# A change to a kernel

A Trainium2 kernel in Tile for eight cores. Each change is traced through the code before it is run; then its result is given, and at the end why.

## The inputs

From the reference program:

~~~python
kernel_name = 'mk_seq_preln_d1_jaxref_r8_b267dd'
~~~

The reference program's inputs, by name, type and shape, before any split over the cores:

~~~text
L0_attn_u: bfloat16 [4, 1024, 128]
L0_attn_nu_log: bfloat16 [64]
L0_attn_theta_log: bfloat16 [64]
L0_attn_gamma_log: bfloat16 [64]
L0_attn_B_re: bfloat16 [64, 128]
L0_attn_B_im: bfloat16 [64, 128]
L0_attn_C_re: bfloat16 [128, 64]
L0_attn_C_im: bfloat16 [128, 64]
L0_attn_D: bfloat16 [128, 128]
L0_ffn_ln1_w: bfloat16 [128]
L0_ffn_ln2_w: bfloat16 [128]
L0_ffn_wq: bfloat16 [128, 128]
L0_ffn_wk: bfloat16 [128, 128]
L0_ffn_wv: bfloat16 [128, 128]
L0_ffn_wo: bfloat16 [128, 128]
L0_ffn_gate_w: bfloat16 [8, 128]
L0_ffn_w1: bfloat16 [8, 256, 128]
L0_ffn_w2: bfloat16 [8, 128, 256]
L0_ffn_w3: bfloat16 [8, 256, 128]
~~~

## The kernel

This version passes the check below.

~~~python
import math
from concourse import mybir, bass
import concourse.tile as tile
dt = mybir.dt
AF = mybir.ActivationFunctionType
ALU = mybir.AluOpType
F32, F32R, F16, BF = dt.float32, dt.float32r, dt.float16, dt.bfloat16
EPS = 1e-5
MAGIC = 12582912.0
def input_shard_spec():
    return {"L0_attn_u": (("core_a", "core_b"), None, None)}
SCALE = 8.0 ** -0.5
CROW = -141.5
ZLO, ZHI = 1e-27, 1e36
def kernel(tc, ins, outs):
    nc = tc.nc
    out = outs[0]
    g = lambda n: ins[n]
    from contextlib import ExitStack
    X = mybir.AxisListType.X
    with ExitStack() as es:
        cp = es.enter_context(tc.sbuf_pool(name="cp", bufs=1))
        wp = es.enter_context(tc.sbuf_pool(name="wp", bufs=2))
        ppool = es.enter_context(tc.sbuf_pool(name="pp", bufs=12))
        psS = es.enter_context(tc.psum_pool(name="psS", bufs=2))
        psM = es.enter_context(tc.psum_pool(name="psM", bufs=3))
        psO = es.enter_context(tc.psum_pool(name="psO", bufs=1))
        V, A, G, T = nc.vector, nc.scalar, nc.gpsimd, nc.tensor
        hv = V.partition_id() % 2
        ht = T.partition_id() % 2
        hg = G.partition_id() % 2
        ut = cp.tile([128, 8, 128], BF, name="ut")
        uv = g("L0_attn_u").rearrange("o (t p) f -> (o p) t f", p=128)
        prow = cp.tile([1, 2, 128], BF, name="prow")
        prow2 = cp.tile([16, 128], BF, name="prow2")
        brow = cp.tile([128, 128], BF, name="brow")
        cst = cp.tile([128, 3, 64], BF, name="cst")
        drow = cp.tile([128, 128], BF, name="drow")
        arow = cp.tile([128, 4, 128], BF, name="arow")
        idf = cp.tile([128, 128], F32, name="idf")
        V.memset(idf[:], 0.0)
        G.affine_select(out=idf[:], in_=idf[:], compare_op=ALU.not_equal, fill=1.0, base=0,
                        pattern=[[-1, 128]], channel_multiplier=1)
        nhalf = cp.tile([128, 8], F32, name="nhalf")
        G.memset(nhalf[:], -0.5)
        def twice(row):
            return row.rearrange("p (a n) -> p a n", a=2)
        def vec2(n):
            return g("L0_attn_" + n)[:].unsqueeze(0).unsqueeze(1).to_broadcast([1, 2, 64])
        dmy = cp.tile([128, 2], F32, name="dmy")
        V.memset(dmy[:], 0.5)
        A.activation(dmy[:, 1:2], dmy[:, 0:1], AF.Exp)
        nc.sync.dma_start(out=twice(prow[:, 0, :]), in_=vec2("theta_log"))
        nc.sync.dma_start(out=ut[:, 0:2, :], in_=uv[:, 0:2, :])
        nc.sync.dma_start(out=twice(prow[:, 1, :]), in_=vec2("nu_log"))
        A.dma_start(out=brow[0:64, :], in_=g("L0_attn_B_re")[:])
        A.dma_start(out=brow[64:128, :], in_=g("L0_attn_B_im")[:])
        G.dma_start(out=twice(prow2[10:11, :]), in_=vec2("gamma_log"))
        G.dma_start(out=prow2[0:1, :], in_=g("L0_ffn_ln1_w")[:].unsqueeze(0))
        G.dma_start(out=prow2[1:2, :], in_=g("L0_ffn_ln2_w")[:].unsqueeze(0))
        G.dma_start(out=prow2[2:10, :], in_=g("L0_ffn_gate_w")[:])
        A.dma_start(out=cst[:, 0, :], in_=g("L0_attn_C_re")[:])
        A.dma_start(out=cst[:, 1, :], in_=g("L0_attn_C_im")[:])
        nc.sync.dma_start(out=drow[:], in_=g("L0_attn_D")[:])
        for i, n in enumerate(("wk", "wq", "wv")):
            nc.sync.dma_start(out=arow[:, i, :], in_=g("L0_ffn_" + n)[:])
        for k in range(1, 4):
            nc.sync.dma_start(out=ut[:, 2 * k:2 * k + 2, :], in_=uv[:, 2 * k:2 * k + 2, :])
        nc.sync.dma_start(out=arow[:, 3, :], in_=g("L0_ffn_wo")[:])
        w1T = cp.tile([128, 2048], BF, name="w1T")
        w3T = cp.tile([128, 2048], BF, name="w3T")
        w2T = cp.tile([128, 2, 1024], BF, name="w2T")
        nc.sync.dma_start_transpose(out=w1T[:], in_=g("L0_ffn_w1").rearrange("e i h -> (e i) h"))
        nc.sync.dma_start_transpose(out=w3T[:], in_=g("L0_ffn_w3").rearrange("e i h -> (e i) h"))
        nc.sync.dma_start_transpose(out=w2T[:], in_=g("L0_ffn_w2").rearrange("e h i -> (e h) i"))
        tio = cp.tile([128, 257], F32, name="tio")
        G.iota(tio[:], pattern=[[1, 257]], base=0, channel_multiplier=0, allow_small_or_imprecise_dtypes=True)
        wx = cp.tile([128, 2, 2, 128], F32R, name="wx")
        G.memset(wx[:].rearrange("p i u (h c) -> p i u h c", h=2)[:, :, :, :, 56:64].bitcast(F32), 0.0)
        io8 = cp.tile([128, 8], F32, name="io8")
        G.iota(io8[:], pattern=[[1, 8]], base=0, channel_multiplier=0, allow_small_or_imprecise_dtypes=True)
        ebase = cp.tile([128, 1], F32, name="ebase")
        G.memset(ebase[:], math.e)
        ones = cp.tile([128, 1], F32, name="ones")
        G.memset(ones[:], 1.0)
        zer = cp.tile([1, 512], BF, name="zer")
        V9 = cp.tile([128, 8, 16, 9], F16, name="V9")
        idb = cp.tile([128, 128], BF, name="idb")
        sgn = cp.tile([128, 2], F32, name="sgn")
        sgn2 = cp.tile([128, 2], F32, name="sgn2")
        swp = cp.tile([128, 128], F32, name="swp")
        ck = cp.tile([128, 3], F32, name="ck")
        mk = cp.tile([128, 8], F32, name="mk")
        c4 = cp.tile([128, 8], F32, name="c4")
        idh2 = idf[:].rearrange("p (h r) -> p r h", h=2)
        def consts_a():
            V.memset(sgn[0:64, 0:1], 1.0)
            V.memset(sgn[64:128, 0:1], -1.0)
            V.memset(sgn[0:64, 1:2], -1.0)
            V.memset(sgn[64:128, 1:2], 1.0)
            V.memset(sgn2[:, 0:1], 1.0)
            V.tensor_copy(sgn2[:, 1:2], sgn[:, 0:1])
            V.tensor_copy(idb[:], idf[:])
        def consts_b():
            V.tensor_copy(swp[:].rearrange("p (a b) -> p a b", a=2)[:, 0, :], idf[:, 64:128])
            V.tensor_copy(swp[:].rearrange("p (a b) -> p a b", a=2)[:, 1, :], idf[:, 0:64])
            V.tensor_reduce(ck[:, 0:1], idh2[:, 56, :], X, ALU.add)
            V.tensor_scalar(ck[:, 1:2], ck[:, 0:1], CROW, None, ALU.mult)
            V.tensor_reduce(ck[:, 2:3], idh2[:, 32:56, :], mybir.AxisListType.XY, ALU.add)
            V.tensor_tensor(ck[:, 2:3], ck[:, 0:1], ck[:, 2:3], ALU.subtract)
            V.tensor_reduce(mk[:].rearrange("p (h x) -> p h x", h=2),
                            idf[:].rearrange("p (h b x d) -> p h x b d", h=2, b=2, x=4), mybir.AxisListType.XY, ALU.add)
            V.tensor_tensor(c4[:].rearrange("p (h x) -> p h x", h=2),
                            idf[:].rearrange("p (h c) -> p h c", h=2)[:, :, 56:57].to_broadcast([128, 2, 4]),
                            mk[:].rearrange("p (h x) -> p h x", h=2), ALU.max)
            V.tensor_copy(mk[:], c4[:])
        ep = cp.tile([128, 4], F32, name="ep")
        rr = cp.tile([128, 1], F32, name="rr")
        fq = cp.tile([128, 2], F32, name="fq")
        ph = cp.tile([128, 2, 257], F32, name="ph")
        rn = cp.tile([128, 2, 257], F32, name="rn")
        tab = cp.tile([128, 2, 257], F32, name="tab")
        lnf = cp.tile([128, 2], F32, name="lnf")
        gT = cp.tile([128, 8], F32R, name="gT")
        bT = cp.tile([128, 2, 128], F32R, name="bT")
        def params():
            pp = psM.tile([128, 4], BF, name="pp", tag="m")
            T.transpose(pp[:, 0:1], prow[:, 0, :], idb[0:1, 0:1])
            A.activation(ep[:, 1:2], pp[:, 0:1], AF.Exp)
            V.tensor_scalar(fq[:], sgn2[:], ep[:, 1:2], 1.0 / (2 * math.pi), ALU.mult, ALU.mult)
            V.tensor_scalar(ph[:, 0, :], tio[:], fq[:, 0:1], 0.25, ALU.mult, ALU.add)
            V.tensor_scalar(ph[:, 1, :], tio[:], fq[:, 1:2], None, ALU.mult)
        def params_r():
            V.tensor_scalar(rn[:], ph[:], MAGIC, -MAGIC, ALU.add, ALU.add)
            V.tensor_tensor(ph[:], ph[:], rn[:], ALU.subtract)
            A.activation(tab[:], ph[:], AF.Sin, scale=6.2831850)
        def params_n():
            pn = psM.tile([128, 4], BF, name="pn", tag="m")
            T.transpose(pn[:, 0:1], prow[:, 1, :], idb[0:1, 0:1])
            A.activation(ep[:, 0:1], pn[:, 0:1], AF.Exp)
            A.activation(rr[:], ep[:, 0:1], AF.Exp, scale=-1.0)
            A.activation(dmy[:, 1:2], rr[:], AF.Sin)
        def params_b():
            pb = psM.tile([128, 128], BF, name="pb", tag="m")
            T.transpose(pb[:], brow[:], idb[:])
            A.copy(bT[:, 0, :], pb[:])
            A.copy(bT[:, 1, 0:64], pb[:, 64:128])
            A.copy(bT[:, 1, 64:128], pb[:, 0:64])
        def params_c():
            pp2 = psM.tile([128, 12], BF, name="pp2", tag="m")
            T.transpose(pp2[:, 0:11], prow2[0:11, :], idb[0:11, 0:11])
            V.tensor_copy(ep[:, 3:4], pp2[:, 10:11])
            G.tensor_tensor(ep[:, 2:3], ebase[:], ep[:, 3:4], ALU.pow)
            V.tensor_scalar(lnf[:, 0:1], pp2[:, 0:1], (1.0 + EPS) ** -0.5, None, ALU.mult)
            V.tensor_copy(lnf[:, 1:2], pp2[:, 1:2])
            V.tensor_copy(gT[:], pp2[:, 2:10])
        wc = cp.tile([128, 2, 128], F32R, name="wc")
        gsg = cp.tile([128, 2], F32, name="gsg")
        dT = cp.tile([128, 128], F32R, name="dT")
        rot = cp.tile([128, 128], F32, name="rot")
        wvo = cp.tile([128, 2, 128], F32R, name="wvo")
        def late_weights():
            pd = psM.tile([128, 128], BF, name="pd", tag="m")
            T.transpose(pd[:], drow[:], idb[:])
            A.copy(dT[:], pd[:])
            for i in range(2):
                pq_ = psM.tile([128, 128], BF, name="pq_", tag="m")
                T.transpose(pq_[:], arow[:, i, :], idb[:])
                pq2 = pq_[:].rearrange("p (u h c) -> p u h c", u=2, h=2)
                wx2 = wx[:, i].rearrange("p u (h c) -> p u h c", h=2)
                A.copy(wx2[:, :, :, 0:32], pq2)
                A.copy(wx2[:, :, :, 32:56], pq2[:, :, :, 0:24])
            pv_ = psM.tile([128, 2, 128], BF, name="pv_", tag="m")
            for i in range(2):
                T.transpose(pv_[:, i, :], arow[:, 2 + i, :], idb[:])
            A.copy(wvo[:], pv_[:])
        def late_wc():
            pc = psM.tile([128, 2, 128], BF, name="pc", tag="m")
            for i in range(2):
                T.transpose(pc[:, i, :], cst[:, i:i + 2, :].rearrange("p a b -> p (a b)"), idb[:])
            V.tensor_tensor(gsg[:], ep[:, 2:3].to_broadcast([128, 2]), sgn[:], ALU.mult)
            for i in range(2):
                A.activation(wc[:, i, :], pc[:, i, :], AF.Copy, scale=gsg[:, i:i + 1])
        x1 = cp.tile([128, 8, 128], F32, name="x1")
        mv1 = cp.tile([128, 8, 2], F32, name="mv1")
        rs1 = cp.tile([128, 8], F32, name="rs1")
        mv2 = cp.tile([128, 8, 2], F32, name="mv2")
        ra2 = cp.tile([128, 2, 8], F32, name="ra2")
        KT = cp.tile([128, 2, 1024], F16, name="KT")
        Qx = [cp.tile([128, 2, 8, 128], F16, name=f"Qx{j}") for j in range(4)]
        wown = [cp.tile([128, 128], F32, name=f"wown{j}") for j in range(4)]
        def stats(dst, src, tag):
            st = wp.tile([128, 6], F32, name="st", tag=tag)
            V.bn_stats(st[:], src)
            V.bn_aggr(dst, st[:])
        def rsq(dst, src, eps, n):
            ve = wp.tile([128, 8], F32, name="ve")
            V.tensor_scalar(ve[:, 0:n], src, eps, None, ALU.add)
            G.tensor_tensor(dst, ve[:, 0:n], nhalf[:, 0:n], ALU.pow)
        ylast = [None]
        def after(inst, ref):
            if ref is not None:
                tc.add_manual_dep(inst.ins, ref.ins.name,
                                  mybir.DependencyInfo(mybir.DependencyClass.NoSync, mybir.DependencyReason.DATA),
                                  reason="order")
        marks = {}
        zk, pv, mm, ms, yy, xx, po, wT = {}, {}, {}, {}, {}, {}, {}, {}
        def norm_u(k):
            q2 = slice(2 * k, 2 * k + 2)
            for t in (2 * k, 2 * k + 1):
                st = wp.tile([128, 6], F32, name="st", tag="st1")
                b = V.bn_stats(st[:], ut[:, t, :])
                after(b, marks.get(k - 1))
                V.bn_aggr(mv1[:, t, :], st[:])
            rsq(rs1[:, q2], mv1[:, q2, 1], EPS, 2)
        zt = {}
        def norm_z(k):
            z = wp.tile([128, 2, 128], F32, name="z")
            for s in range(2):
                t = 2 * k + s
                V.tensor_scalar(z[:, s, :], ut[:, t, :], mv1[:, t, 0:1], rs1[:, t:t + 1],
                                                   ALU.subtract, ALU.mult)
            zt[k] = z
        def proj_u(k):
            z = zt[k]
            pz = psM.tile([128, 256], F32, name="pz", tag="m")
            for s in range(2):
                T.transpose(pz[:, s * 128:s * 128 + 128], z[:, s, :], idf[:])
            zk[k] = wp.tile([128, 256], F32R, name="zk")
            if k == 0:
                A.copy(zk[k][:], pz[:])
                pv[k] = psS.tile([128, 2, 256], F32, name="pv0", tag="S")
            else:
                V.tensor_copy(zk[k][:], pz[:])
                pv[k] = psM.tile([128, 2, 256], F32, name="pv", tag="m")
            for i in range(2):
                T.matmul(pv[k][:, i, :], bT[:, i, :], zk[k][:], start=True, stop=True)
        def modulate(k):
            mm[k] = wp.tile([128, 2, 256], F32, name="mm")
            mi = V.tensor_tensor(mm[k][:], pv[k][:], tab[:, :, 0:256], ALU.mult)
            if k:
                marks[k] = mi
            ms[k] = wp.tile([128, 256], F32, name="ms")
            (V if k == 0 else G).tensor_tensor(ms[k][:], mm[k][:, 0, :], mm[k][:, 1, :], ALU.add)
        def scan(k):
            yy[k] = wp.tile([128, 256], F32, name="y")
            if k == 0:
                init = 0.0
            else:
                pi = psM.tile([128, 1], F32, name="pi", tag="m")
                T.matmul(pi[:], rot[:], yy[k - 1][:, 255:256], start=True, stop=True)
                ini = wp.tile([128, 1], F32, name="ini")
                V.tensor_copy(ini[:], pi[:])
                init = ini[:]
            V.tensor_tensor_scan(yy[k][:], rr[:].to_broadcast([128, 256]), ms[k][:], init, ALU.mult, ALU.add)
            xx[k] = wp.tile([128, 2, 256], F32R, name="xx")
            V.tensor_tensor(xx[k][:], tab[:, :, 0:256], yy[k][:].unsqueeze(1).to_broadcast([128, 2, 256]), ALU.mult)
        def out_x(k):
            q2 = slice(2 * k, 2 * k + 2)
            po = psM.tile([128, 2, 128], F32, name="po", tag="m")
            for s in range(2):
                T.matmul(po[:, s, :], zk[k][:, 128 * s:128 * s + 128], dT[:], start=(s == 0), stop=False,
                         skip_group_check=True)
            for s in range(2):
                c = slice(128 * s, 128 * s + 128)
                T.matmul(po[:, s, :], xx[k][:, 0, c], wc[:, 0, :], start=False, stop=False, skip_group_check=True)
                T.matmul(po[:, s, :], xx[k][:, 1, c], wc[:, 1, :], start=False, stop=(s == 1), skip_group_check=True)
            xi = V.tensor_tensor(x1[:, q2, :], po[:], ut[:, q2, :], ALU.add)
            if k == 0:
                marks[0] = xi
            for t in (2 * k, 2 * k + 1):
                stats(mv2[:, t, :], x1[:, t, :], "st2")
            rsq(ra2[:, 1, q2], mv2[:, q2, 1], EPS * EPS / (1.0 + EPS), 2)
        def norm_x(k):
            wn = wp.tile([128, 2, 128], F32, name="wn")
            for s in range(2):
                t = 2 * k + s
                V.tensor_scalar(wn[:, s, :], x1[:, t, :], mv2[:, t, 0:1], ra2[:, 1, t:t + 1], ALU.subtract, ALU.mult)
            pw = psM.tile([128, 256], F32, name="pw", tag="m")
            for s in range(2):
                T.transpose(pw[:, s * 128:s * 128 + 128], wn[:, s, :], idf[:])
            wT[k] = wp.tile([128, 256], F32R, name="wT")
            V.tensor_scalar(wT[k][:], pw[:], lnf[:, 0:1], None, ALU.mult)
        def qkv(k):
            q2 = slice(2 * k, 2 * k + 2)
            w = wT[k]
            if k == 0:
                pqk = psS.tile([128, 2, 512], F32, name="pqk", tag="S")
                pq = pqk[:, 0, 0:256].rearrange("p (u q) -> p u q", u=2)
                pk = pqk[:, 1].rearrange("p (u q) -> p u q", u=2)
            else:
                pq = psM.tile([128, 2, 128], F32, name="pq", tag="m")
                pk = psM.tile([128, 2, 256], F32, name="pk", tag="m")
            for u in range(2):
                T.matmul(pq[:, u, :], wx[:, 1, u, :], w[:, bass.ds(ht * 128, 128)], start=True, stop=True)
            hq = wp.tile([128, 2, 128], F16, name="hq")
            V.tensor_scalar(hq[:], pq[:], ck[:, 1:2], None, ALU.add)
            q2t = wp.tile([128, 2, 128], F16, name="q2t")
            V.scalar_tensor_tensor(q2t[:], hq[:], ck[:, 2:3], pq[:], ALU.mult, ALU.add)
            for u in range(2):
                T.matmul(pk[:, u, :], wx[:, 0, u, :], w[:], start=True, stop=True)
            kd = KT[:, :, 256 * k:256 * k + 256]
            if k == 0:
                A.activation(kd, pk[:], AF.Identity, bias=ck[:, 0:1])
            else:
                V.tensor_scalar(kd, pk[:], ck[:, 0:1], None, ALU.add)
            for x in range(8):
                if k == 0 and x % 3 == 1:
                    A.activation(Qx[k][:, :, x, :], q2t[:], AF.Copy, scale=mk[:, x:x + 1])
                else:
                    V.tensor_scalar(Qx[k][:, :, x, :], q2t[:], mk[:, x:x + 1], None, ALU.mult)
            pvv = psM.tile([128, 2, 128], F32, name="pvv", tag="m")
            for s in range(2):
                T.matmul(pvv[:, s, :], w[:, s * 128:s * 128 + 128], wvo[:, 0, :], start=True, stop=True)
            V.tensor_copy(V9[:, q2, :, 0:8], pvv[:].rearrange("p s (h d) -> p s h d", d=8))
            if k == 0:
                V.tensor_scalar(rot[:], swp[:], tab[:, 1, 256:257], None, ALU.mult)
                V.scalar_tensor_tensor(rot[:], idf[:], tab[:, 0, 256:257], rot[:], ALU.mult, ALU.add)
        def wown_all():
            rsq(ra2[:, 0, :], mv2[:, :, 1], EPS, 8)
            for k in range(4):
                G.tensor_scalar(wown[k][:], x1[:, bass.ds(hg + 2 * k, 1), :].rearrange("p a f -> p (a f)"),
                                mv2[:, bass.ds(hg + 2 * k, 1), 0], ra2[:, 0, bass.ds(hg + 2 * k, 1)],
                                ALU.subtract, ALU.mult)
        O = {}
        cnt = [0] * 4
        lag = []
        def open_o(js):
            Ob = psO.tile([128, 3, 16, 9], F32, name="Ob", tag="O")
            n = len(js) * 144
            T.matmul(Ob[:].rearrange("p c h d -> p (c h d)")[:, 0:n], zer[:, 0:128], zer[:, 0:n],
                     start=True, stop=True, skip_group_check=True)
            for i, j in enumerate(js):
                O[j] = Ob[:, i]
        def unit(j, kt, u):
            S = psS.tile([128, 8, 128], F32, name="S", tag="S")
            for ii in range(2):
                T.matmul(S[:, 4 * ii:4 * ii + 4, :], KT[:, u, kt * 128:kt * 128 + 128],
                         Qx[j][:, u, 4 * ii:4 * ii + 4, :], start=True, stop=True)
            P = ppool.tile([128, 8, 128], BF, name="P")
            A.activation(P[:], S[:], AF.Exp, scale=SCALE)
            lag.append((j, kt, u, P))
            while len(lag) > 2:
                flush()
        def flush():
            j, kt, u, P = lag.pop(0)
            cnt[j] += 1
            for x in range(8):
                hd = 8 * u + x
                T.matmul(O[j][:, hd, :], P[:, x, :], V9[:, kt, hd, :],
                         start=False, stop=(cnt[j] == 16), skip_group_check=True)
        resA = cp.tile([128, 3, 128], BF, name="resA")
        resB = cp.tile([128, 128], BF, name="resB")
        evA = cp.tile([128, 8, 3, 128], BF, name="evA")
        evB = cp.tile([128, 8, 128], BF, name="evB")
        zall = cp.tile([128, 4, 16], F32, name="zall")
        on = [cp.tile([128, 16, 8], F32, name=f"on{j}") for j in range(4)]
        def evac(j):
            V.tensor_copy(zall[:, j, :], O[j][:, :, 8])
            rz = wp.tile([128, 16], F32, name="rz")
            V.reciprocal(rz[:], zall[:, j, :])
            V.tensor_tensor(on[j][:], O[j][:, :, 0:8], rz[:].unsqueeze(2).to_broadcast([128, 16, 8]), ALU.mult)
        def post(j):
            pt = psM.tile([128, 128], F32, name="pt", tag="m")
            T.transpose(pt[:], on[j][:].rearrange("p h d -> p (h d)"), idf[:])
            oT = wp.tile([128, 128], F32R, name="oT")
            V.tensor_copy(oT[:], pt[:])
            pa = psM.tile([128, 128], F32, name="pa", tag="m")
            T.matmul(pa[:], oT[:], wvo[:, 1, :], start=True, stop=True)
            h = wp.tile([128, 128], F32, name="h")
            V.tensor_tensor(h[:], pa[:], wown[j][:], ALU.add)
            yield
            mh = wp.tile([128, 2], F32, name="mh")
            stats(mh[:], h[:], "st3")
            mq = wp.tile([128, 1], F32, name="mq")
            V.scalar_tensor_tensor(mq[:], mh[:, 0:1], mh[:, 0:1], mh[:, 1:2], ALU.mult, ALU.add)
            rh = wp.tile([128, 1], F32, name="rh")
            rsq(rh[:], mq[:], EPS, 1)
            hn = wp.tile([128, 128], F32, name="hn")
            V.tensor_scalar(hn[:], h[:], rh[:], None, ALU.mult)
            yield
            ph_ = psM.tile([128, 128], F32, name="ph_", tag="m")
            T.transpose(ph_[:], hn[:], idf[:])
            hTr = wp.tile([128, 128], F32R, name="hTr")
            V.tensor_scalar(hTr[:], ph_[:], lnf[:, 1:2], None, ALU.mult)
            hT = wp.tile([128, 128], F16, name="hT")
            G.tensor_copy(hT[:], hTr[:].bitcast(F32))
            acc = wp.tile([128, 128], F32, name="acc")
            V.tensor_tensor(acc[:], h[:], x1[:, bass.ds(hv + 2 * j, 1), :].rearrange("p a f -> p (a f)"), ALU.add)
            yield
            pl = psM.tile([128, 8], F32, name="pl", tag="m")
            T.matmul(pl[:], hTr[:], gT[:], start=True, stop=True)
            lg = wp.tile([128, 8], F32, name="lg")
            V.tensor_copy(lg[:], pl[:])
            mx = wp.tile([128, 8], F32, name="mx")
            ix = wp.tile([128, 8], dt.uint32, name="ix")
            V.max(mx[:], lg[:])
            V.max_index(ix[:], mx[:], lg[:])
            ixf = wp.tile([128, 2], F32, name="ixf")
            V.tensor_copy(ixf[:], ix[:, 0:2])
            dd = wp.tile([128, 1], F32, name="dd")
            V.tensor_tensor(dd[:], mx[:, 1:2], mx[:, 0:1], ALU.subtract)
            ee = wp.tile([128, 1], F32, name="ee")
            G.tensor_tensor(ee[:], ebase[:], dd[:], ALU.pow)
            rw = wp.tile([128, 2], F32, name="rw")
            V.tensor_scalar(rw[:, 0:1], ee[:], 1.0, 2.0, ALU.add, ALU.mult)
            V.reciprocal(rw[:, 0:1], rw[:, 0:1])
            V.tensor_tensor(rw[:, 1:2], rw[:, 0:1], ee[:], ALU.mult)
            g0 = wp.tile([128, 8], F32, name="g0")
            V.tensor_scalar(g0[:], io8[:], ixf[:, 0:1], rw[:, 0:1], ALU.is_equal, ALU.mult)
            g1 = wp.tile([128, 8], F32, name="g1")
            V.tensor_scalar(g1[:], io8[:], ixf[:, 1:2], rw[:, 1:2], ALU.is_equal, ALU.mult)
            gt = wp.tile([128, 8], F32, name="gt")
            V.tensor_tensor(gt[:], g0[:], g1[:], ALU.add)
            yield
            dst = resA[:, j, :] if j < 3 else resB[:]
            hs, ths = {}, {}
            def up(pr, w, which):
                if j == 3:
                    if which == 0:
                        hs[pr, 2] = psS.tile([128, 2, 4, 128], F32, name="hp", tag="S")
                    hx = hs[pr, 2][:, which]
                else:
                    hx = psM.tile([128, 4, 128], F32, name="hx", tag="m")
                hs[pr, which] = hx
                for b in range(4):
                    e, hf = 2 * pr + b // 2, b % 2
                    ws = slice(e * 256 + hf * 128, e * 256 + hf * 128 + 128)
                    T.matmul(hx[:, b, :], w[:, ws], hT[:], start=True, stop=True)
            def act(pr):
                th = wp.tile([128, 4, 128], F16, name="th")
                A.activation(th[:], hs[pr, 0][:], AF.Tanh, scale=0.5)
                ths[pr] = th
            up(0, w1T, 0)
            up(0, w3T, 1)
            act(0)
            for pr in range(4):
                aa = wp.tile([128, 4, 128], F32, name="aa")
                V.scalar_tensor_tensor(aa[:], ths[pr][:], 1.0, hs[pr, 0][:], ALU.add, ALU.mult)
                if pr < 3:
                    up(pr + 1, w1T, 0)
                    act(pr + 1)
                hb = wp.tile([128, 4, 128], BF, name="hb")
                V.tensor_tensor(hb[:], aa[:], hs[pr, 1][:], ALU.mult)
                if pr < 3:
                    up(pr + 1, w3T, 1)
                Y = psM.tile([128, 2, 128], F32, name="Y", tag="m")
                for b in range(4):
                    e, hf = 2 * pr + b // 2, b % 2
                    T.matmul(Y[:, b // 2, :], hb[:, b, :], w2T[:, hf, e * 128:e * 128 + 128],
                             start=(hf == 0), stop=(hf == 1))
                for b in range(2):
                    e = 2 * pr + b
                    V.scalar_tensor_tensor(dst if e == 7 else acc[:], Y[:, b, :], gt[:, e:e + 1], acc[:],
                                           ALU.mult, ALU.add)
                yield
        def run(gen):
            for _ in gen:
                pass
        def safe_attention(j):
            for hd in range(16):
                S = psS.tile([128, 1024], F32, name="Sx", tag="S")
                for c in range(2):
                    T.matmul(S[:, 512 * c:512 * c + 512], Qx[j][:, hd // 8, hd % 8, :],
                             KT[:, hd // 8, 512 * c:512 * c + 512], start=True, stop=True)
                nm = wp.tile([128, 1], F32, name="nm")
                V.tensor_reduce(nm[:], S[:], X, ALU.max)
                V.tensor_scalar(nm[:], nm[:], -SCALE, None, ALU.mult)
                Px = ppool.tile([128, 8, 128], BF, name="Px", tag="P")
                A.activation(Px[:].rearrange("p a k -> p (a k)"), S[:], AF.Exp, bias=nm[:], scale=SCALE)
                pX = psM.tile([128, 8, 128], BF, name="pX", tag="m")
                for kt in range(8):
                    T.transpose(pX[:, kt, :], Px[:, kt, :], idb[:])
                Pt = ppool.tile([128, 8, 128], BF, name="Pt", tag="P")
                V.tensor_copy(Pt[:], pX[:])
                px = psM.tile([128, 9], F32, name="px", tag="m")
                for kt in range(8):
                    T.matmul(px[:], Pt[:, kt, :], V9[:, kt, hd, :], start=(kt == 0), stop=(kt == 7))
                rx = wp.tile([128, 1], F32, name="rx")
                V.reciprocal(rx[:], px[:, 8:9])
                V.tensor_scalar(on[j][:, hd, :], px[:, 0:8], rx[:], None, ALU.mult)
        def units(j, kts):
            for kt in kts:
                for u in range(2):
                    unit(j, kt, u)
        with tc.manual_schedule(engines={mybir.EngineType.DVE, mybir.EngineType.Pool}):
            consts_a()
            consts_b()
            norm_u(0)
            params()
            G.tensor_copy(cst[:, 2, :], cst[:, 0, :])
            norm_z(0)
            params_n()
            params_b()
            proj_u(0)
            params_r()
            params_c()
            modulate(0)
            G.memset(V9[:], 1.0)
            G.memset(zer[:], 0.0)
            late_wc()
            late_weights()
            A.activation(dmy[:, 1:2], tab[:, 0, 0:1], AF.Exp)
            scan(0)
            out_x(0)
            norm_x(0)
            qkv(0)
        open_o([0, 1, 2])
        norm_u(1)
        norm_z(1)
        proj_u(1)
        modulate(1)
        scan(1)
        out_x(1)
        norm_u(2)
        norm_z(2)
        proj_u(2)
        norm_x(1)
        modulate(2)
        qkv(1)
        scan(2)
        units(0, (0, 1))
        out_x(2)
        norm_u(3)
        norm_z(3)
        proj_u(3)
        norm_x(2)
        modulate(3)
        qkv(2)
        scan(3)
        units(0, (2, 3))
        out_x(3)
        norm_x(3)
        qkv(3)
        units(1, range(4))
        units(0, (4, 5))
        units(1, (4, 5))
        wown_all()
        G.tensor_copy(evA[:, 0, 0, 0:1], KT[:, 0, 1023:1024])
        G.tensor_copy(evB[:, 0, 0:1], KT[:, 0, 1023:1024])
        units(0, (6, 7))
        units(1, (6,))
        evac(0)
        run(post(0))
        units(1, (7,))
        units(2, (0,))
        evac(1)
        run(post(1))
        units(2, range(1, 8))
        while lag:
            flush()
        evac(2)
        run(post(2))
        open_o([3])
        units(3, range(8))
        while lag:
            flush()
        evac(3)
        gd = cp.tile([128, 64], F32, name="gd")
        zf = zall[:].rearrange("p a b -> p (a b)")
        gs = cp.tile([128, 1], F32, name="gs")
        V.tensor_scalar(gd[:], zf, ZLO, None, ALU.is_ge)
        V.scalar_tensor_tensor(gd[:], zf, ZHI, gd[:], ALU.is_le, ALU.mult)
        V.tensor_reduce(gs[:], gd[:], X, ALU.add)
        pg = psM.tile([1, 1], F32, name="pg", tag="m")
        T.matmul(pg[:], gs[:], ones[:], start=True, stop=True)
        flag = cp.tile([1, 1], dt.int32, name="flag")
        V.tensor_scalar(flag[:], pg[:], 64.0 * 128 - 0.5, None, ALU.is_lt)
        fv = nc.values_load(flag[0:1, 0:1], min_val=0, max_val=1)
        with tc.If(fv > 0, preferred_fallthrough_block=False):
            for j in range(4):
                safe_attention(j)
                if j < 3:
                    run(post(j))
        with tc.collective(replica_groups=[list(range(8))], shared_outs=[evA[:], evB[:]], sems=2) as cc:
            cc.remote_dma_broadcast_einops(evA[:].rearrange("p r j c -> p r (j c)"), resA[:].rearrange("p j c -> p (j c)"),
                                           remote_sem=cc.sems[0], repeat="R p f -> S p R f")
            run(post(3))
            cc.remote_dma_broadcast_einops(evB[:], resB[:], remote_sem=cc.sems[1], repeat="R p f -> S p R f")
            cc.wait_inc(cc.sems[0], 16, acquire=[evA[:]])
            ov = out.rearrange("b (j h p) c -> b h p j c", j=4, h=2)
            for r in range(8):
                nc.sync.dma_start(out=ov[r // 2, r % 2, :, 0:3], in_=evA[:, r])
            cc.wait_inc(cc.sems[1], 16, acquire=[evB[:]])
            ow = out.rearrange("b (j h p) c -> j p b h c", j=4, h=2)[3]
            ev = evB[:].rearrange("p (b h) c -> p b h c", h=2)
            for b in range(4):
                nc.sync.dma_start(out=ow[:, b], in_=ev[:, b])
~~~

## The check

Each version is built for the chip and then run in the instruction-level simulator with its race detector on. The run must end, and the outputs must be finite and agree with the reference within bounds. A version can fail by a data race, a semaphore race, a deadlock, NaN or inf, wrong values, a read of memory that it has not written, or a refusal by the build. The simulator fills memory that was never written with NaN and refuses most reads of bytes that still belong to an earlier tile. Tile gives a tile its slot at its first write; tiles of one tag take their slots in the order in which the code first writes them, while other ready work may be reordered; a deadlock over slots is found when the kernel is built. The race detector takes semaphore waits and drains, with what follows from them, as order. Queue order serves between TensorE's matmuls and transposes, except in the row-tile case below; on another engine it does not order a compute instruction's write after an earlier compute instruction's read, whatever the distance. It also counts as data races, when nothing orders them, two engines on one PSUM bank and 32-partition quadrant, reads included; two matmuls from different row tiles of one tiling mode into one bank and quadrant; and two Pool instructions in which different Q7 cores both read or both write the same 16 partitions, the cores being counted from each operand's start partition. A wait on an engine's compute instruction covers its earlier compute instructions. Most reads of SBUF or PSUM bytes last written under another tensor's name are refused, padding included.

## Change 1, to the kernel above

~~~diff
--- before.py
+++ after.py
@@ -187,8 +187,10 @@
         mv2 = cp.tile([128, 8, 2], F32, name="mv2")
         ra2 = cp.tile([128, 2, 8], F32, name="ra2")
         KT = cp.tile([128, 2, 1024], F16, name="KT")
-        Qx = [cp.tile([128, 2, 8, 128], F16, name=f"Qx{j}") for j in range(4)]
-        wown = [cp.tile([128, 128], F32, name=f"wown{j}") for j in range(4)]
+        Qall = cp.tile([128, 4, 2, 8, 128], F16, name="Qall")
+        Qx = [Qall[:, j] for j in range(4)]
+        wown = cp.tile([128, 4, 128], F32, name="wown")
+        x1o = cp.tile([128, 4, 128], F32, name="x1o")
         def stats(dst, src, tag):
             st = wp.tile([128, 6], F32, name="st", tag=tag)
             V.bn_stats(st[:], src)
@@ -319,7 +321,8 @@
         def wown_all():
             rsq(ra2[:, 0, :], mv2[:, :, 1], EPS, 8)
             for k in range(4):
-                G.tensor_scalar(wown[k][:], x1[:, bass.ds(hg + 2 * k, 1), :].rearrange("p a f -> p (a f)"),
+                G.tensor_copy(x1o[:, k, :], x1[:, bass.ds(hg + 2 * k, 1), :].rearrange("p a f -> p (a f)"))
+                G.tensor_scalar(wown[:, k, :], x1[:, bass.ds(hg + 2 * k, 1), :].rearrange("p a f -> p (a f)"),
                                 mv2[:, bass.ds(hg + 2 * k, 1), 0], ra2[:, 0, bass.ds(hg + 2 * k, 1)],
                                 ALU.subtract, ALU.mult)
         O = {}
@@ -354,22 +357,26 @@
         evA = cp.tile([128, 8, 3, 128], BF, name="evA")
         evB = cp.tile([128, 8, 128], BF, name="evB")
         zall = cp.tile([128, 4, 16], F32, name="zall")
-        on = [cp.tile([128, 16, 8], F32, name=f"on{j}") for j in range(4)]
+        on = cp.tile([128, 4, 16, 8], F32, name="on")
         def evac(j):
             V.tensor_copy(zall[:, j, :], O[j][:, :, 8])
             rz = wp.tile([128, 16], F32, name="rz")
             V.reciprocal(rz[:], zall[:, j, :])
-            V.tensor_tensor(on[j][:], O[j][:, :, 0:8], rz[:].unsqueeze(2).to_broadcast([128, 16, 8]), ALU.mult)
-        def post(j):
+            V.tensor_tensor(on[:, j], O[j][:, :, 0:8], rz[:].unsqueeze(2).to_broadcast([128, 16, 8]), ALU.mult)
+        def at(t, j):
+            if isinstance(j, int):
+                return t[:, j]
+            v = t[:, bass.ds(j, 1)]
+            return v.rearrange("p a f -> p (a f)") if len(v.shape) == 3 else v.rearrange("p a h d -> p (a h) d")
+        def head(j, hT, acc, gt, silu=False):
             pt = psM.tile([128, 128], F32, name="pt", tag="m")
-            T.transpose(pt[:], on[j][:].rearrange("p h d -> p (h d)"), idf[:])
+            T.transpose(pt[:], at(on, j).rearrange("p h d -> p (h d)"), idf[:])
             oT = wp.tile([128, 128], F32R, name="oT")
             V.tensor_copy(oT[:], pt[:])
             pa = psM.tile([128, 128], F32, name="pa", tag="m")
             T.matmul(pa[:], oT[:], wvo[:, 1, :], start=True, stop=True)
             h = wp.tile([128, 128], F32, name="h")
-            V.tensor_tensor(h[:], pa[:], wown[j][:], ALU.add)
-            yield
+            V.tensor_tensor(h[:], pa[:], at(wown, j), ALU.add)
             mh = wp.tile([128, 2], F32, name="mh")
             stats(mh[:], h[:], "st3")
             mq = wp.tile([128, 1], F32, name="mq")
@@ -378,16 +385,12 @@
             rsq(rh[:], mq[:], EPS, 1)
             hn = wp.tile([128, 128], F32, name="hn")
             V.tensor_scalar(hn[:], h[:], rh[:], None, ALU.mult)
-            yield
             ph_ = psM.tile([128, 128], F32, name="ph_", tag="m")
             T.transpose(ph_[:], hn[:], idf[:])
             hTr = wp.tile([128, 128], F32R, name="hTr")
             V.tensor_scalar(hTr[:], ph_[:], lnf[:, 1:2], None, ALU.mult)
-            hT = wp.tile([128, 128], F16, name="hT")
-            G.tensor_copy(hT[:], hTr[:].bitcast(F32))
-            acc = wp.tile([128, 128], F32, name="acc")
-            V.tensor_tensor(acc[:], h[:], x1[:, bass.ds(hv + 2 * j, 1), :].rearrange("p a f -> p (a f)"), ALU.add)
-            yield
+            (A.copy if silu else G.tensor_copy)(hT[:], hTr[:].bitcast(F32))
+            V.tensor_tensor(acc[:], h[:], at(x1o, j), ALU.add)
             pl = psM.tile([128, 8], F32, name="pl", tag="m")
             T.matmul(pl[:], hTr[:], gT[:], start=True, stop=True)
             lg = wp.tile([128, 8], F32, name="lg")
@@ -403,66 +406,66 @@
             ee = wp.tile([128, 1], F32, name="ee")
             G.tensor_tensor(ee[:], ebase[:], dd[:], ALU.pow)
             rw = wp.tile([128, 2], F32, name="rw")
-            V.tensor_scalar(rw[:, 0:1], ee[:], 1.0, 2.0, ALU.add, ALU.mult)
+            V.tensor_scalar(rw[:, 0:1], ee[:], 1.0, 1.0 if silu else 2.0, ALU.add, ALU.mult)
             V.reciprocal(rw[:, 0:1], rw[:, 0:1])
             V.tensor_tensor(rw[:, 1:2], rw[:, 0:1], ee[:], ALU.mult)
             g0 = wp.tile([128, 8], F32, name="g0")
             V.tensor_scalar(g0[:], io8[:], ixf[:, 0:1], rw[:, 0:1], ALU.is_equal, ALU.mult)
             g1 = wp.tile([128, 8], F32, name="g1")
             V.tensor_scalar(g1[:], io8[:], ixf[:, 1:2], rw[:, 1:2], ALU.is_equal, ALU.mult)
-            gt = wp.tile([128, 8], F32, name="gt")
             V.tensor_tensor(gt[:], g0[:], g1[:], ALU.add)
-            yield
-            dst = resA[:, j, :] if j < 3 else resB[:]
+        def up(hx, pr, w, hT):
+            for b in range(4):
+                e, hf = 2 * pr + b // 2, b % 2
+                ws = slice(e * 256 + hf * 128, e * 256 + hf * 128 + 128)
+                T.matmul(hx[:, b, :], w[:, ws], hT[:], start=True, stop=True)
+        def down(pr, hb, gt, dst, acc0, acc):
+            Y = psM.tile([128, 2, 128], F32, name="Y", tag="m")
+            for b in range(4):
+                e, hf = 2 * pr + b // 2, b % 2
+                T.matmul(Y[:, b // 2, :], hb[:, b, :], w2T[:, hf, e * 128:e * 128 + 128],
+                         start=(hf == 0), stop=(hf == 1))
+            for b in range(2):
+                e = 2 * pr + b
+                V.scalar_tensor_tensor(dst if e == 7 else acc[:], Y[:, b, :], gt[:, e:e + 1],
+                                       acc0[:] if e == 0 else acc[:], ALU.mult, ALU.add)
+        def moe(hT, acc0, gt, acc, dst):
             hs, ths = {}, {}
-            def up(pr, w, which):
-                if j == 3:
-                    if which == 0:
-                        hs[pr, 2] = psS.tile([128, 2, 4, 128], F32, name="hp", tag="S")
-                    hx = hs[pr, 2][:, which]
-                else:
-                    hx = psM.tile([128, 4, 128], F32, name="hx", tag="m")
-                hs[pr, which] = hx
-                for b in range(4):
-                    e, hf = 2 * pr + b // 2, b % 2
-                    ws = slice(e * 256 + hf * 128, e * 256 + hf * 128 + 128)
-                    T.matmul(hx[:, b, :], w[:, ws], hT[:], start=True, stop=True)
+            def upm(pr, w, which):
+                hs[pr, which] = psM.tile([128, 4, 128], F32, name="hx", tag="m")
+                up(hs[pr, which], pr, w, hT)
             def act(pr):
-                th = wp.tile([128, 4, 128], F16, name="th")
-                A.activation(th[:], hs[pr, 0][:], AF.Tanh, scale=0.5)
-                ths[pr] = th
-            up(0, w1T, 0)
-            up(0, w3T, 1)
+                ths[pr] = wp.tile([128, 4, 128], F16, name="th")
+                A.activation(ths[pr][:], hs[pr, 0][:], AF.Tanh, scale=0.5)
+            upm(0, w1T, 0)
+            upm(0, w3T, 1)
             act(0)
             for pr in range(4):
                 aa = wp.tile([128, 4, 128], F32, name="aa")
                 V.scalar_tensor_tensor(aa[:], ths[pr][:], 1.0, hs[pr, 0][:], ALU.add, ALU.mult)
                 if pr < 3:
-                    up(pr + 1, w1T, 0)
+                    upm(pr + 1, w1T, 0)
                     act(pr + 1)
                 hb = wp.tile([128, 4, 128], BF, name="hb")
                 V.tensor_tensor(hb[:], aa[:], hs[pr, 1][:], ALU.mult)
                 if pr < 3:
-                    up(pr + 1, w3T, 1)
-                Y = psM.tile([128, 2, 128], F32, name="Y", tag="m")
-                for b in range(4):
-                    e, hf = 2 * pr + b // 2, b % 2
-                    T.matmul(Y[:, b // 2, :], hb[:, b, :], w2T[:, hf, e * 128:e * 128 + 128],
-                             start=(hf == 0), stop=(hf == 1))
-                for b in range(2):
-                    e = 2 * pr + b
-                    V.scalar_tensor_tensor(dst if e == 7 else acc[:], Y[:, b, :], gt[:, e:e + 1], acc[:],
-                                           ALU.mult, ALU.add)
-                yield
-        def run(gen):
-            for _ in gen:
-                pass
-        def safe_attention(j):
-            for hd in range(16):
+                    upm(pr + 1, w3T, 1)
+                down(pr, hb, gt, dst, acc0, acc)
+        def post(j):
+            hT = wp.tile([128, 128], F16, name="hT")
+            acc = wp.tile([128, 128], F32, name="acc")
+            gt = wp.tile([128, 8], F32, name="gt")
+            head(j, hT, acc, gt)
+            moe(hT, acc, gt, acc, resA[:, j, :])
+        def safe_attention():
+            Qf = Qall[:].rearrange("p j u x q -> p (j u x) q")
+            Kf = KT[:].rearrange("p u k -> p (u k)")
+            onf = on[:].rearrange("p j h d -> p (j h) d")
+            with tc.For_i(0, 64, 1) as i:
                 S = psS.tile([128, 1024], F32, name="Sx", tag="S")
                 for c in range(2):
-                    T.matmul(S[:, 512 * c:512 * c + 512], Qx[j][:, hd // 8, hd % 8, :],
-                             KT[:, hd // 8, 512 * c:512 * c + 512], start=True, stop=True)
+                    T.matmul(S[:, 512 * c:512 * c + 512], Qf[:, bass.ds(i, 1), :].rearrange("p a q -> p (a q)"),
+                             Kf[:, bass.ds(((i // 8) % 2) * 1024 + 512 * c, 512)], start=True, stop=True)
                 nm = wp.tile([128, 1], F32, name="nm")
                 V.tensor_reduce(nm[:], S[:], X, ALU.max)
                 V.tensor_scalar(nm[:], nm[:], -SCALE, None, ALU.mult)
@@ -475,10 +478,11 @@
                 V.tensor_copy(Pt[:], pX[:])
                 px = psM.tile([128, 9], F32, name="px", tag="m")
                 for kt in range(8):
-                    T.matmul(px[:], Pt[:, kt, :], V9[:, kt, hd, :], start=(kt == 0), stop=(kt == 7))
+                    T.matmul(px[:], Pt[:, kt, :], V9[:, kt, bass.ds(i % 16, 1), :].rearrange("p a d -> p (a d)"),
+                             start=(kt == 0), stop=(kt == 7))
                 rx = wp.tile([128, 1], F32, name="rx")
                 V.reciprocal(rx[:], px[:, 8:9])
-                V.tensor_scalar(on[j][:, hd, :], px[:, 0:8], rx[:], None, ALU.mult)
+                V.tensor_scalar(onf[:, bass.ds(i, 1), :].rearrange("p a d -> p (a d)"), px[:, 0:8], rx[:], None, ALU.mult)
         def units(j, kts):
             for kt in kts:
                 for u in range(2):
@@ -541,21 +545,44 @@
         units(0, (6, 7))
         units(1, (6,))
         evac(0)
-        run(post(0))
+        post(0)
         units(1, (7,))
         units(2, (0,))
         evac(1)
-        run(post(1))
+        post(1)
         units(2, range(1, 8))
         while lag:
             flush()
         evac(2)
-        run(post(2))
+        post(2)
         open_o([3])
         units(3, range(8))
         while lag:
             flush()
         evac(3)
+        A.activation(dmy[:, 1:2], zall[:, 3, 0:1], AF.Silu)
+        hT3 = cp.tile([128, 128], F16, name="hT3")
+        acc3 = cp.tile([128, 128], F32, name="acc3")
+        gt3 = cp.tile([128, 8], F32, name="gt3")
+        hTx = cp.tile([128, 128], F16, name="hTx")
+        accx = cp.tile([128, 128], F32, name="accx")
+        accy = cp.tile([128, 128], F32, name="accy")
+        gtx = cp.tile([128, 8], F32, name="gtx")
+        resX = cp.tile([128, 4, 128], BF, name="resX")
+        head(3, hT3, acc3, gt3, silu=True)
+        hp = {}
+        sl = {}
+        def up3(pr):
+            up(hp[pr][:, 0], pr, w1T, hT3)
+            up(hp[pr][:, 1], pr, w3T, hT3)
+        def act3(pr):
+            A.activation(sl[pr][:], hp[pr][:, 0], AF.Silu)
+        def start3(pr):
+            hp[pr] = psS.tile([128, 2, 4, 128], F32, name="hp", tag="S")
+            sl[pr] = wp.tile([128, 4, 128], F32, name="sl")
+            up3(pr)
+            act3(pr)
+        start3(0)
         gd = cp.tile([128, 64], F32, name="gd")
         zf = zall[:].rearrange("p a b -> p (a b)")
         gs = cp.tile([128, 1], F32, name="gs")
@@ -568,14 +595,25 @@
         V.tensor_scalar(flag[:], pg[:], 64.0 * 128 - 0.5, None, ALU.is_lt)
         fv = nc.values_load(flag[0:1, 0:1], min_val=0, max_val=1)
         with tc.If(fv > 0, preferred_fallthrough_block=False):
-            for j in range(4):
-                safe_attention(j)
-                if j < 3:
-                    run(post(j))
+            safe_attention()
+            with tc.For_i(0, 4, 1) as jx:
+                head(jx, hTx, accx, gtx)
+                moe(hTx, accx, gtx, accy, resX[:, bass.ds(jx, 1), :].rearrange("p a c -> p (a c)"))
+            V.tensor_copy(resA[:], resX[:, 0:3, :])
+            V.tensor_copy(hT3[:], hTx[:])
+            V.tensor_copy(acc3[:], accx[:])
+            V.tensor_scalar(gt3[:], gtx[:], 2.0, None, ALU.mult)
+            up3(0)
+            act3(0)
         with tc.collective(replica_groups=[list(range(8))], shared_outs=[evA[:], evB[:]], sems=2) as cc:
             cc.remote_dma_broadcast_einops(evA[:].rearrange("p r j c -> p r (j c)"), resA[:].rearrange("p j c -> p (j c)"),
                                            remote_sem=cc.sems[0], repeat="R p f -> S p R f")
-            run(post(3))
+            for pr in range(4):
+                if pr < 3:
+                    start3(pr + 1)
+                hb = wp.tile([128, 4, 128], BF, name="hb")
+                V.tensor_tensor(hb[:], sl[pr][:], hp[pr][:, 1], ALU.mult)
+                down(pr, hb, gt3, resB[:], acc3, acc3)
             cc.remote_dma_broadcast_einops(evB[:], resB[:], remote_sem=cc.sems[1], repeat="R p f -> S p R f")
             cc.wait_inc(cc.sems[0], 16, acquire=[evA[:]])
             ov = out.rearrange("b (j h p) c -> b h p j c", j=4, h=2)
~~~

### Trace

1. Hunks in diff order.
 - `Qx` becomes four views of one tile `Qall` [128,4,2,8,128]. `wown` becomes one tile, and `x1o` [128,4,128] is new.
 - `wown_all` gains a Pool copy into `x1o[:, k, :]`.
 - `on` becomes one tile. `at()` selects block j by an int or by `bass.ds`.
 - `post` is split into `head`, `up`, `down` and `moe`; the yields go.
 - `safe_attention` becomes a 64-trip `For_i`.
 - `post(0..2)` are called directly. Block 3 gets `hT3, acc3, gt3`, `start3(0)` (psS tag "S", wp tag "sl") and Silu.
 - The If body becomes two loops, copies, `up3(0)` and `act3(0)`.
 - `run(post(3))` in the collective becomes a pr loop over `start3`, `hb` and `down`.

2. Do the Qall views index right? `Qx = [Qall[:, j] ...]` has shape [128,2,8,128]. `Qx[k][:, :, x, :]` gives [128,2,128], matching `q2t`. `Qx[j][:, u, 4 * ii:4 * ii + 4, :]` gives [128,4,128], or 512 columns and one bank. Blocks are 4096 B each, 16 KiB in all, the same bytes as before. If dependencies were kept for the whole tile, a write of block 1 would only wait for earlier accesses to block 0; these follow program order, so no cycle can arise from them.

3. Is `x1o` written before it is read, and with the right half? `G.tensor_copy(x1o[:, k, :], x1[:, bass.ds(hg + 2 * k, 1), :]...)` selects tile 2k + core%2. The old reader used `hv + 2 * j`, with `hv` also being partition_id % 2, so the value is identical. `wown_all()` stands before the first `post(0)`, and all four x1 pairs are written by `out_x(3)` before it. Both Pool operands are SBUF and start at partition 0, so each Q7 core stays in its own 16 partitions.

4. `head` against the old `post`. `at(on, 0)` is `on[:, 0]`, [128,16,8], rearranged to [128,128]. `h` adds `at(wown, j)`. `hT`, `acc` and `gt` are now created in `post` and first written inside `head`, each with its own tag. The psM order pt, pa, ph_, pl is unchanged, and each is read out by VectorE before its slot comes round. Removing the yields changes nothing, since `run` drained each generator at once.

5. `moe` with three psM slots: at pr=0, hx(w1) and hx(w3) take two and the next w1 takes the third. `aa` frees the first w1, `hb` frees the first w3, the next w3 takes a freed slot, and Y takes the other. The middle trips repeat this. At pr=3 no new `upm` is made and Y has a slot. In `post`, `acc0` and `acc` are the same tile, so e=0 reads and writes acc, and e=7 goes to `resA[:, j, :]`. This equals the old chain.

6. Does Silu keep the scale? The old product was (tanh(x/2)+1)·x·w3 = 2·silu(x)·w3, with weight 1/(2(1+ee)). Block 3 uses silu(x)·w3 with `1.0 if silu else 2.0`, giving 1/(1+ee). The second weight is `rw[:, 0:1]` times ee, so both carry the same factor. In the If, `gtx` has the half weight and `gt3` is set to `gtx * 2.0`, so the factors agree there too.

7. Silu operands: `A.activation(sl[pr][:], hp[pr][:, 0], AF.Silu)` reads PSUM and writes fp32 SBUF, which ScalarE may do. The Trainium skill's page "ScalarE: Activation LUTs" names Silu among the functions and says a back-end pass puts the needed table load before an activation. The dummy reads `zall[:, 3, 0:1]`, written by `evac(3)`, a positive sum of exponentials. `A.copy(hT[:], hTr[:].bitcast(F32))` converts SBUF fp32 to fp16, which is legal.

8. PSUM banks of `hp`: [128,2,4,128] fp32 is 4096 B, exactly the two-bank S slot. w1 results lie in its first bank and w3 results in the second. ScalarE reads the first while TensorE may write the second, so the banks differ. Each of the four matmuls in a bank starts and stops alone, so a cleared bit loses no partial sum. `hb` takes `sl` from SBUF and only one PSUM input, as the skill's PSUM page requires.

9. Slots of tag "S" with two buffers: `hp[0]` is first written before the If and stays live. Inside the If, Sx takes the other slot, is read by the reduce and the Exp, and is released. In the collective, pr=0 starts `hp[1]` in that slot, then `hb` frees `hp[0]`. At pr=1 `hp[2]` takes slot 0 once `hb` of trip 0 has read it, and at pr=2 `hp[3]` takes `hp[1]`'s slot. At pr=3 nothing starts. Could `hp[pr+1]` need a reader that comes later in its queue? The reader of `hp[pr-1]` precedes it in the code on every engine. `sl` with two slots follows the same rhythm. No cycle appears.

10. The fallback loop, by hand: `Qf` has index j·16+u·8+x. For i=0, u=(0//8)%2=0 and head 0. For i=27, j=1, u=1, x=3; Kf starts at 1024+512c and V9 head is 27%16=11=8+3. For i=63 the last K slice is 1536 to 2048, inside 2·1024. `onf` row 63 is j=3, h=15. Ranks: `V9[:, kt, ds, :]` is [128,1,9], flattened to [128,9]. All fit. The register slice as stationary operand in `T.matmul` and `T.transpose` is new; the base used one only as moving operand. No printed line refuses it, and the Trainium skill does not say otherwise.

11. The head loop in the If: `at(wown, jx)` is rank 3 and gives [128,128]; `at(on, jx)` is rank 4 and gives [128,16,8]. `moe(hTx, accx, gtx, accy, ...)` leaves `accx` whole, because e=0 reads `acc0` and writes `accy`. After jx=3, `hTx`, `accx` and `gtx` hold block 3, copied into `hT3`, `acc3` and `gt3`; `up3(0)` and `act3(0)` then rebuild `hp[0]` and `sl[0]`. `resX[:, 0:3, :]` was written by trips 0 to 2. When the branch is not taken, nothing later reads `accx`, `resX` or `hTx`.

12. The collective tail: pr=0, e=0 reads and writes `acc3`; at pr=3, e=7 goes to `resB[:]` before the broadcast. `resA` is complete before its own broadcast, and the semaphore lines and the acquires of evA and evB are untouched.

13. Space: growth is x1o 2 KiB, sl 4 KiB, resX 1 KiB and about 2 KiB of small tiles, some 9 KiB. The large tiles (Qall 16, the three FFN weights 12, P 24, evA 6, the wp pairs near 45) stay far below 208 KiB.

14. Weighing: no fault was met on the path that runs with the flag at 0. The riskiest new access on that path is `hp[0]` held across the If, closed by `start3(pr + 1)` using the second S slot while `hb` frees the first. The remaining doubt is the builder's handling of register-indexed stationary operands and nested `For_i` in the If, and the simulator's Silu. The forecast is a pass.

Verdict before the run: it passes the check (chance of passing: 77 in 100).

### Result

The version was refused by the build.

~~~text
AssertionError: a register-held lhsT / LDWEIGHTS address is not supported with float32 operands
~~~

## Trying a fix

The message refuses a stationary operand (lhsT) whose address sits in a register when the operands are float32. In `head`, `T.transpose(pt[:], at(on, j)..., idf[:])` makes its input the stationary operand, and `on` is F32. With j = 0 to 3 as Python ints, `at` gives a fixed address. The fallback calls `head(jx, hTx, accx, gtx)` with the `For_i` variable, so `at` slices by `bass.ds(j, 1)`. Step 10 weighed register slices as stationary operands without separating the dtypes. The other such operand, the `Qf` slice in `safe_attention`, is F16 and outside this refusal; the `Kf` and `V9` slices are moving operands, and `wown`, `x1o` and `resX` are sliced by VectorE. A repair can give TensorE the selected block at a fixed address, in fp32. A VectorE copy in `head`, for a register index only, keeps the loop and leaves the main path alone.

~~~diff
--- before.py
+++ after.py
@@ -371,5 +371,10 @@
         def head(j, hT, acc, gt, silu=False):
             pt = psM.tile([128, 128], F32, name="pt", tag="m")
-            T.transpose(pt[:], at(on, j).rearrange("p h d -> p (h d)"), idf[:])
+            onj = at(on, j).rearrange("p h d -> p (h d)")
+            if not isinstance(j, int):
+                onc = wp.tile([128, 128], F32, name="onc")
+                V.tensor_copy(onc[:], onj)
+                onj = onc[:]
+            T.transpose(pt[:], onj, idf[:])
             oT = wp.tile([128, 128], F32R, name="oT")
             V.tensor_copy(oT[:], pt[:])
~~~

The transpose in the fallback now reads `onc` at a fixed address, so no float32 stationary operand is held in a register. The copy is fp32 to fp32 and keeps the values. The new tile has its own tag and two slots of 512 B, 1 KiB per partition, well inside the space left. The remaining risk is a second fault behind the refusal: the slots around the loops inside the If, `hp[0]` held across it, or Silu in the simulator. A pass is likelier than not. Chance of passing: 75 in 100.

The patched version passed the check.

The run confirms that the build accepts the fixed-address transpose and the register-indexed `Qf`; the patched version was not run on a chip. The result does not say whether the fallback arm was entered, so its values are not shown as tested. For the check the patch cures the fault. It keeps the whole change and adds only a VectorE copy in the register case and 1 KiB of SBUF per partition. The code shows no second place to mend.

## Why change 1 failed

The rule that decides the case comes from the message: a stationary operand in float32 needs an address that no register holds. The Trainium skill's page "TensorE: Matmul & The Clock Gate" gives a transpose as `out = in.T @ identity`, and a matmul as `lhsT.T @ rhs`, so the transposed data is the stationary operand. Before the change, `on[j][:]` with a Python j kept that address fixed.

On a chip. The build refuses this version, so no program exists and nothing reaches a chip.

The trace in hindsight. Step 10 reached the right kind of access and closed it wrongly: "No printed line refuses it". It rested on the absence of a rule and treated the users alike without comparing dtypes.

Step 11 then checked `at(on, jx)` for shape only, [128,16,8], and not for its role as stationary operand. Step 14 kept "register-indexed stationary operands" as a remaining doubt, but it limited its riskiest access to the path with the flag at 0, although the build must accept the fallback body too.

The code alone could single out the one stationary operand that was both register-indexed and fp32. It could not show that the build refuses it. Step 10 rightly noted that the base gave no precedent: `w[:, bass.ds(ht * 128, 128)]` is a moving operand.

To carry over. When a Python loop over TensorE work becomes a runtime loop, list each register-indexed operand with its role and dtype: here a register-held address was refused for a float32 stationary operand, the data of a transpose, while the fp16 one was accepted.
